# A change to a kernel

A Trainium2 kernel in raw Bass. Each change is traced through the code before it is run; then its result is given, and at the end why.

## The inputs

From the reference program:

~~~python
kernel_name = 'mk_metaformer_d1_conv_nchw384_r4_fc019b'
~~~

The reference program's inputs, by name, type and shape:

~~~text
x: float32 [1, 96, 48, 48]
L0_conv_w_qkv: float32 [288, 96]
L0_conv_b_qkv: float32 [288]
L0_conv_w_dw: float32 [288, 1, 3, 3]
L0_conv_b_dw: float32 [288]
L0_conv_w_proj: float32 [96, 96]
L0_conv_b_proj: float32 [96]
L0_conv_temperature: float32 [8, 1, 1]
L0_conv_a1: float32 [1]
L0_conv_a2: float32 [1]
L0_conv_a3: float32 [1]
L0_conv_a4: float32 [1]
L0_ffn_gate_w: float32 [96, 4]
L0_ffn_gate_b: float32 [4]
L0_ffn_w1: float32 [4, 96, 384]
L0_ffn_b1: float32 [4, 384]
L0_ffn_w2: float32 [4, 384, 96]
L0_ffn_b2: float32 [4, 96]
~~~

## The kernel

This version passes the check below. Parts that the changes do not touch are left out, as marked.

~~~python
import concourse.bass as bass
from concourse import mybir
from contextlib import ExitStack
F32 = mybir.dt.float32
F32R = mybir.dt.float32r
BF16 = mybir.dt.bfloat16
I32 = mybir.dt.int32
ALU = mybir.AluOpType
ACT = mybir.ActivationFunctionType
AX = mybir.AxisListType
C = 96
IMG = 48
TOK = IMG * IMG
POOL = IMG // 2
PIX = POOL * POOL
PAD = POOL + 2
HEADS = 8
DH = C // HEADS
KEEP = (DH // 2, DH * 2 // 3, DH * 3 // 4, DH * 4 // 5)
E = 4
HID = 4 * C
HT = HID // 128
NH = E * HT
CH = 384
NCH = TOK // CH
TPC = CH // 128
NT = TOK // 128
# ... lines 28 to 34 stand in the diff
HP = PIX // 2
P_QKV = 0
# ... lines 37 to 43 stand in the diff
P_B2 = P_A + 4
P_END = P_B2 + E
K_ID = 0
K_BLK = K_ID + 128
# ... lines 48 to 55 stand in the diff
        def sb(name, shape, dt=F32):
            return ctx.enter_context(nc.sbuf_tensor(name, shape, dt))
        def sem(name):
            return ctx.enter_context(nc.semaphore(name))
        psum = ctx.enter_context(nc.psum_tensor("psum", [128, 8 * BANK], F32))
        def bank(b, rows=C, cols=BANK, at=0):
            return psum[0:rows, b * BANK + at:b * BANK + at + cols]
        xs = sb("xs", [C, TOK])
        pars = sb("pars", [C + 1, P_END])
        cst = sb("cst", [128, K_END])
        ident = cst[:, K_ID:K_ID + 128]
        ident_b = sb("ident_b", [128, 128], BF16)
        sel_b = sb("sel_b", [128, E * C], BF16)
        sels = sb("sels", [3 * E, E * C])
        gate_r = sb("gate_r", [C + 1, 2 * E], F32R)
        w1s = sb("w1s", [C + 1, E * HID])
        w1_hi = sb("w1_hi", [C + 1, E * HID], F32R)
        w1_lo = sb("w1_lo", [C + 1, E * HID], F32R)
        w2s = sb("w2s", [128, NH * C])
        w2_hi = sb("w2_hi", [128, NH * C], F32R)
        w2_lo = sb("w2_lo", [128, NH * C], F32R)
        xT = sb("xT", [128, NT * C])
# ... lines 78 to 100 stand in the diff
        sc_blk = sb("sc_blk", [C, C])
        sc = sb("sc", [C, DH])
        nmax = sb("nmax", [C, 1])
        ex = sb("ex", [C, DH])
        above = sb("above", [C, DH * DH])
        equal = sb("equal", [C, DH * DH])
        rank = sb("rank", [C, DH])
# ... lines 108 to 113 stand in the diff
        go = sb("go", [C, PIX])
        pr = sb("pr", [C, PIX])
        g8 = sb("g8", [128, NT * 2 * E])
        vprod = sb("vprod", [C, 2 * PIX])
        gs = sb("gs", [128, NT * E])
        gm = sb("gm", [128, NT])
        ge = sb("ge", [128, NT * E])
# ... lines 121 to 123 left out
        gparts = sb("gparts", [128, NT * 3 * E], BF16)
        gateT = sb("gateT", [128, TOK], BF16)
        gb = sb("gb", [C, 2 * CH])
        hf = sb("hf", [128, 2 * 2 * CH])
        h_hi = sb("h_hi", [128, HB * 2 * CH], F32R)
        h_lo = sb("h_lo", [128, HB * 2 * CH], F32R)
        yg = sb("yg", [C, 2 * CH])
        x_in = sem("x_in")
        xt_in = [sem(f"xt_in{i}") for i in range(2)]
# ... lines 133 to 149 stand in the diff
        kconv_done, k_ready = sem("kconv_done"), sem("k_ready")
        qtap_done, qconv_done = sem("qtap_done"), sem("qconv_done")
        vprod_done, v_ready = sem("vprod_done"), sem("v_ready")
        ssq_done, rnorm_done = sem("ssq_done"), sem("rnorm_done")
        qkT_done, qkT_copied = sem("qkT_done"), sem("qkT_copied")
        rk_spread, score_done = sem("rk_spread"), sem("score_done")
# ... lines 156 to 163 stand in the diff
        l1_done, gelu_done, h_split, l2_done = sem("l1_done"), sem("gelu_done"), sem("h_split"), sem("l2_done")
        gb_done, gb_copied, y_gated, acc_done = sem("gb_done"), sem("gb_copied"), sem("y_gated"), sem("acc_done")
        out_done = sem("out_done")
        block = ctx.enter_context(nc.Block())
        def padded(g):
            return pooled[:, g * PAD * PAD:(g + 1) * PAD * PAD].rearrange("p (a b) -> p a b", b=PAD)
        def tap(g, t, r0=0, rows=POOL):
            dy, dx = divmod(t, 3)
# ... lines 172 to 177 stand in the diff
        def _(sp):
            hw = NT // 2 * C
            sp.dma_start(xT[:, 0:hw], xt[:, 0:hw]).then_inc(xt_in[0], 16)
            sp.dma_start(pars[:, :], par).then_inc(par_in, 16)
            sp.dma_start(w1s[0:C, :].rearrange("p (e h) -> p e h", e=E),
                         w1.rearrange("e d h -> d e h")).then_inc(w1_in, 16)
            sp.dma_start(w1s[C:C + 1, :], b1).then_inc(w1_in, 16)
            sp.dma_start(w2s[:, :].rearrange("p (j d) -> p j d", d=C),
                         w2.rearrange("e (t p) d -> p (e t) d", p=128)).then_inc(w2_in, 16)
            with sp.Fori(0, NCH) as c:
                sp.wait_ge(acc_done, c * E + E)
                sp.dma_start(out[:, bass.ds(c * CH, CH)], cols(xs, c)).then_inc(out_done, 16)
# ... lines 190 to 230 stand in the diff
                    if e:
                        pool.wait_ge(acc_done, c * E + e)
                    pool.tensor_tensor(cols(xs, c), cols(xs, c), cols(yg, e % 2), ALU.add).then_inc(acc_done, 1)
        @block.scalar
        def _(act):
            hw = NT // 2 * C
            act.dma_start(cst[:, :], const).then_inc(cst_in, 16)
            act.dma_start(xT[:, hw:], xt[:, hw:]).then_inc(xt_in[1], 16)
            act.dma_start(sels[:, :], sel).then_inc(sel_in, 16)
            act.dma_start(xs[:, :], x).then_inc(x_in, 16)
# ... lines 241 to 252 stand in the diff
                                   bias=pars[0:C, P_BDW + 2:P_BDW + 3]).then_inc(vprod_done, 1)
                else:
                    if t >= 3:
# ... lines 256 to 283 stand in the diff
                act.wait_ge(av_done, b + 1)
                act.activation(go[:, b * HP:(b + 1) * HP], bank(6 + b, cols=HP), ACT.Gelu).then_inc(gelu_o, 1)
            for b in range(2):
# ... lines 287 to 306 stand in the diff
                    if not (first and p < 2):
                        act.wait_ge(h_split, 2 * (c * NPAIR + p - 1))
                    act.activation(cols(hf, p % 2, 2 * CH).rearrange("p (j n) -> p j n", n=CH),
# ... lines 310 to 316 stand in the diff
                            act.activation(gateT[0:3 * E, b * 768:(b + 1) * 768],
# ... lines 318 to 324 stand in the diff
            with act.Fori(1, NCH) as c:
                chunk(c)
            for q in range(NPAIR - LAG, NPAIR):
                gates(NCH - 1, q)
        @block.vector
        def _(dve):
            chain = [0]
            def link(ins):
# ... lines 333 to 345 stand in the diff
                    z = slice(half * NT // 2, (half + 1) * NT // 2)
                    for k in tiles:
                        ready(k)
                        ins = dve.bn_stats(stats[:, k * 6:(k + 1) * 6], src(k))
                    link(ins)
                    for k in tiles:
                        ins = dve.bn_aggr(mv[:, 2 * k:2 * k + 2], stats[:, k * 6:(k + 1) * 6])
# ... lines 353 to 377 stand in the diff
                for b in range(2):
                    o = grid(qkc[:, b * HP:(b + 1) * HP])
                    i = tap(0, t, b * POOL // 2, POOL // 2)
                    if t == 0:
                        ins = dve.tensor_scalar(o, i, w, pars[0:C, P_BDW:P_BDW + 1], ALU.mult, ALU.add)
                    else:
                        dve.wait_ge(qtap_done, 2 * (t - 1) + b + 1)
                        ins = dve.scalar_tensor_tensor(o, i, w, o, ALU.mult, ALU.add)
# ... lines 386 to 392 stand in the diff
            link(dve.tensor_tensor(rk_blk[:, :], bank(1, cols=C), cst[0:C, K_BLK:K_BLK + C], ALU.mult))
            dve.wait_ge(score_done, 1)
            link(dve.scalar_tensor_tensor(sc_blk[:, :], bank(0, cols=C), rqt[:, 0:1], rk_blk[:, :], ALU.mult, ALU.mult))
            link(dve.tensor_reduce(sc[:, :], sc_blk[:, :].rearrange("p (h d) -> p d h", d=DH), AX.X, ALU.add))
            dve.tensor_reduce(nmax[:, :], sc[:, :], AX.X, ALU.max, negate=True).then_inc(nmax_done, 1)
# ... lines 398 to 404 left out
            link(dve.tensor_reduce(rank[:, :], sq3(above), AX.X, ALU.add))
            dve.wait_ge(exp_done, 1)
            for i, k in enumerate(KEEP):
                ins = dve.scalar_tensor_tensor(kept[:, i * DH:(i + 1) * DH], rank[:, :], float(k), ex[:, :],
                                               ALU.is_lt, ALU.mult, accum_out=ksum[:, i:i + 1])
# ... lines 410 to 419 stand in the diff
                              ALU.mult).then_inc(att_ready, 1)
# ... lines 421 to 447 stand in the diff
                link(dve.reciprocal(gm[:, :], gm[:, :]))
                link(dve.tensor_tensor(g3(gs), g3(ge), per_e(gm), ALU.mult))
                g4 = lambda t: t[:, :].rearrange("p (t i j) -> p t i j", i=E, j=E)
                gother = g3(gs).unsqueeze(2).broadcast_to([128, NT, E, E])
                gown = g3(gs).unsqueeze(3).broadcast_to([128, NT, E, E])
# ... lines 453 to 460 left out
                link(dve.tensor_scalar(gm[:, :], gm[:, :], 1e-9, None, ALU.add))
                link(dve.reciprocal(gm[:, :], gm[:, :]))
                link(dve.tensor_tensor(g3(gate), g3(gate), per_e(gm), ALU.mult))
                part = gparts[:, :].rearrange("p (t k e) -> p t k e", k=3, e=E)
                link(dve.tensor_copy(part[:, :, 0], g3(gate)))
# ... lines 466 to 481 stand in the diff
                    dve.wait_ge(gelu_done, n + 1)
                    if not (first and p < HB):
                        dve.wait_ge(l2_done, 2 * (n - HB + 1))
                    h = cols(hf, p % 2, 2 * CH)
                    hi, lo = cols(h_hi, p % HB, 2 * CH), cols(h_lo, p % HB, 2 * CH)
# ... lines 487 to 496 stand in the diff
            with dve.Fori(1, NCH) as c:
                chunk(c)
            for q in range(NPAIR - LAG, NPAIR):
# ... lines 500 to 534 stand in the diff
                    at = g * PIX + b * HP + t * C
                    ins = pe.transpose(bank(4 + 2 * g + b, cols=C, at=t * C), qkc[:, at:at + C], ident[0:C, 0:C])
                ins.then_inc(qkT_done, 1)
            pe.wait_ge(pool_done, 18)
# ... lines 539 to 555 stand in the diff
            pe.wait_ge(v_ready, 8)
            for b in range(2):
                pe.matmul(bank(6 + b, cols=HP), attT[:, :], vc[:, b * HP:(b + 1) * HP],
                          start=True, stop=True).then_inc(av_done, 1)
            for b in range(2):
# ... lines 561 to 634 stand in the diff
            for q in range(NPAIR - LAG, NPAIR):
                second_product(NCH - 1, q)
def _constants():
    import numpy as np
# ... lines 639 to 681 left out
~~~

## The check

Each version is built for the chip and then run in the instruction-level simulator with its race detector on. The run must end, and the outputs must be finite and agree with the reference within bounds. A version can fail by a data race, a semaphore race, a deadlock, NaN or inf, wrong values, a read of memory that it has not written, or a refusal by the build. The simulator fills memory that was never written with NaN and refuses most reads of bytes that still belong to an earlier tile. The race detector takes semaphore waits and drains, with what follows from them, as order. Queue order serves between TensorE's matmuls and transposes, except in the row-tile case below; on another engine it does not order a compute instruction's write after an earlier compute instruction's read, whatever the distance. It also counts as data races, when nothing orders them, two engines on one PSUM bank and 32-partition quadrant, reads included; two matmuls from different row tiles of one tiling mode into one bank and quadrant; and two Pool instructions in which different Q7 cores both read or both write the same 16 partitions, the cores being counted from each operand's start partition. A wait on an engine's compute instruction covers its earlier compute instructions. Most reads of SBUF or PSUM bytes last written under another tensor's name are refused, padding included.

## Change 1, to the kernel above

~~~diff
--- before.py
+++ after.py
@@ -28,7 +28,9 @@
 HALF = NCH // 2
 NPAIR = NH // 2
 LAG = 2
-GATE_STEP = 2
+IDLE = (0, 0, 0, 0, 0, 0, 0, 0)
+BY_SCALAR = (1, 4)
+QKV_BANKS = (0, 1, 2, 3, 6, 7)
 HB = 3
 BANK = 512
 TB = PIX // C
@@ -37,7 +39,8 @@
 P_PROJ = P_QKV + 3 * C
 P_GATE = P_PROJ + C
 P_DW = P_GATE + E
-P_BDW = P_DW + 27
+P_SPLIT = P_DW + 27
+P_BDW = P_SPLIT
 P_BPROJ = P_BDW + 3
 P_TEMP = P_BPROJ + 1
 P_A = P_TEMP + 1
@@ -48,8 +51,11 @@
 K_TRI = K_BLK + C
 K_TRIE = K_TRI + DH * DH
 K_END = K_TRIE + E * E
-def last_pair(e):
-    return (HT * e + HT - 1) // 2
+QKV_ORDER = [(g, c) for half in range(2) for g in (2, 1, 0) for c in range(half * HALF, (half + 1) * HALF)]
+def finished(q, first):
+    if first:
+        return {3: (0, 1), 4: (2,), 5: (3,)}.get(q, ())
+    return tuple(e for e in range(E) if (HT * e + HT - 1) // 2 == q)
 def build(nc, x, xt, par, b1, w1, w2, const, sel, out):
     ctx = ExitStack()
     with ctx:
@@ -78,23 +84,32 @@
         xnT = sb("xnT", [128, NT * C])
         stats = sb("stats", [128, NT * 6])
         mv = sb("mv", [128, NT * 2])
-        xn = sb("xn", [C + 1, TOK])
+        xn = sb("xn", [C, TOK])
         xn_hi = sb("xn_hi", [C + 1, TOK], F32R)
         xn_lo = sb("xn_lo", [C + 1, TOK], F32R)
         var = sb("var", [128, NT])
         seed = sb("seed", [128, NT])
         nhalf = sb("nhalf", [128, NT])
         newton = sb("newton", [128, NT])
+        newton2 = sb("newton2", [128, NT])
+        nmr = sb("nmr", [128, NT])
         pooled = sb("pooled", [C, 3 * PAD * PAD])
         qkc = sb("qkc", [C, 2 * PIX])
         qkT = sb("qkT", [C, 2 * PIX])
         vc = sb("vc", [C, PIX])
-        diag = sb("diag", [C, 9 * C])
+        par_hi = sb("par_hi", [C + 1, P_SPLIT], F32R)
+        par_lo = sb("par_lo", [C + 1, P_SPLIT], F32R)
+        diag_hi = sb("diag_hi", [C, 9 * C], F32R)
+        diag_lo = sb("diag_lo", [C, 9 * C], F32R)
+        kp_hi = sb("kp_hi", [C, PAD * PAD], F32R)
+        kp_lo = sb("kp_lo", [C, PAD * PAD], F32R)
+        idle_b = sb("idle_b", [128, BANK], BF16)
         sqj = sb("sqj", [C, PIX])
         ssq = sb("ssq", [C, 2])
         n2 = sb("n2", [C, 2])
         n2h = sb("n2h", [C, 2])
         n2t = sb("n2t", [C, 2])
+        n2u = sb("n2u", [C, 2])
         rnorm = sb("rnorm", [C, 2])
         rqt = sb("rqt", [C, 1])
         rk_blk = sb("rk_blk", [C, C])
@@ -108,6 +123,7 @@
         kept = sb("kept", [C, 4 * DH])
         ksum = sb("ksum", [C, 4])
         coef = sb("coef", [C, 4])
+        scaled = sb("scaled", [C, 4 * DH])
         att = sb("att", [C, DH])
         att_blk = sb("att_blk", [C, C])
         attT = sb("attT", [C, C])
@@ -133,17 +149,17 @@
         sel_in = sem("sel_in")
         par_in, cst_in, w1_in, w2_in = sem("par_in"), sem("cst_in"), sem("w1_in"), sem("w2_in")
         ones_set = sem("ones_set")
-        rows_set = sem("rows_set")
+        idle_set = sem("idle_set")
+        par_split = sem("par_split")
+        kp_split = sem("kp_split")
         lastrow_set = sem("lastrow_set")
         ident_set = sem("ident_set")
         diag_set = sem("diag_set")
         sel_set = sem("sel_set")
         w_split = sem("w_split")
         dve_chain = sem("dve_chain")
-        act_chain = sem("act_chain")
-        pool_chain = sem("pool_chain")
         ln = [{n: sem(f"ln{i}_{n}") for n in
-               ("stats", "normed", "turned", "xn")} for i in range(2)]
+               ("rstd", "by_vector", "by_scalar", "turned", "hi", "lo")} for i in range(2)]
         x2T_done = sem("x2T_done")
         gate_split = sem("gate_split")
         qkv_done, pool_done = sem("qkv_done"), sem("pool_done")
@@ -156,8 +172,7 @@
         nmax_done, exp_done = sem("nmax_done"), sem("exp_done")
         att_ready, attT_done, attT_copied = sem("att_ready"), sem("attT_done"), sem("attT_copied")
         av_done, gelu_o, proj_done, proj_ready = sem("av_done"), sem("gelu_o"), sem("proj_done"), sem("proj_ready")
-        x2_ready = sem("x2_ready")
-        split_hi, split_lo = sem("split_hi"), sem("split_lo")
+        x2_ready = [sem("x2_ready_vector"), sem("x2_ready_gpsimd")]
         gscore_done, gscore_copied, gsub_done, gexp_done, gparts_done = (
             sem("gscore_done"), sem("gscore_copied"), sem("gsub_done"), sem("gexp_done"), sem("gparts_done"))
         gT_done, gT_copied = sem("gT_done"), sem("gT_copied")
@@ -172,6 +187,15 @@
             return padded(g)[:, r0 + dy:r0 + dy + rows, dx:dx + POOL]
         def grid(ap):
             return ap.rearrange("p (a b) -> p a b", b=POOL)
+        def turn_bank(i, c):
+            return c % 2 if i == 1 and c < HALF else 4 + c % 2
+        def tap_of(t, ap, b):
+            dy, dx = divmod(t, 3)
+            r = b * POOL // 2 + dy
+            return ap[:, :].rearrange("p (a b) -> p a b", b=PAD)[:, r:r + POOL // 2, dx:dx + POOL]
+        def x2_views(b, y):
+            xv = xs[:, b * TOK // 2:(b + 1) * TOK // 2].rearrange("p (a y b x) -> p y a b x", y=2, b=POOL, x=2)
+            return xv[:, y], grid(pr[:, b * HP:(b + 1) * HP]).unsqueeze(3).broadcast_to([C, POOL // 2, POOL, 2])
         def cols(ap, c, n=CH):
             return ap[:, bass.ds(c * n, n)]
         @block.sync
@@ -190,41 +214,58 @@
             sp.wait_ge(out_done, 16 * NCH)
         @block.gpsimd
         def _(pool):
-            chain = [0]
-            def link(ins):
-                chain[0] += 1
-                ins.then_inc(pool_chain, 1)
-                pool.wait_ge(pool_chain, chain[0])
+            def low(dst, src, hi, done):
+                return pool.tensor_tensor(dst, src, hi.bitcast(F32), ALU.subtract).then_inc(done, 1)
             pool.memset(pooled[:, :], 0.0).then_inc(ones_set, 1)
-            pool.memset(gateT[:, :].bitcast(F32), 0.0).then_inc(ones_set, 1)
-            pool.wait_ge(par_in, 16)
-            pool.wait_ge(cst_in, 16)
-            for t in range(9):
-                pool.tensor_scalar(diag[:, t * C:(t + 1) * C], ident[0:C, 0:C],
-                                   pars[0:C, P_DW + 9 + t:P_DW + 10 + t], None, ALU.mult).then_inc(diag_set, 1)
-            pool.memset(sel_b[:, :].bitcast(F32), 0.0).then_inc(sel_set, 1)
-            pool.wait_ge(sel_set, 1)
-            pool.wait_ge(sel_in, 16)
-            pool.tensor_copy(sel_b[0:3 * E, :], sels[:, :]).then_inc(sel_set, 1)
-            pool.wait_ge(sel_set, 2)
-            pool.wait_ge(gate_split, 1)
-            pool.tensor_tensor(gate_r[:, E:2 * E], pars[:, P_GATE:P_GATE + E], gate_r[:, 0:E].bitcast(F32),
-                               ALU.subtract).then_inc(gate_split, 1)
-            pool.wait_ge(gate_split, 2)
+            pool.wait_ge(ones_set, 1)
             pool.memset(xn_hi[C:C + 1, :].bitcast(F32), 1.0).then_inc(lastrow_set, 1)
             pool.memset(xn_lo[C:C + 1, :].bitcast(F32), 0.0).then_inc(lastrow_set, 1)
             pool.wait_ge(lastrow_set, 2)
+            pool.wait_ge(par_in, 16)
+            pool.wait_ge(par_split, 1)
+            low(par_lo[:, :], pars[:, 0:P_SPLIT], par_hi[:, :], par_split)
+            pool.wait_ge(par_split, 2)
+            pool.wait_ge(cst_in, 16)
+            for c in range(NCH):
+                pool.wait_ge(ln[0]["hi"], c + 1)
+                low(cols(xn_lo, c)[0:C], cols(xn, c), cols(xn_hi, c)[0:C], ln[0]["lo"])
+                for t in range(3 * c, 3 * c + 3):
+                    src, dst = ((par_hi, diag_hi), (par_lo, diag_lo))[t // 9]
+                    w = P_DW + 9 + t % 9
+                    pool.tensor_scalar(dst[:, t % 9 * C:(t % 9 + 1) * C], ident[0:C, 0:C],
+                                       src[0:C, w:w + 1].bitcast(F32), None, ALU.mult).then_inc(diag_set, 1)
+            pool.wait_ge(kp_split, 1)
+            low(kp_lo[:, :], pooled[:, PAD * PAD:2 * PAD * PAD], kp_hi[:, :], kp_split)
             for t in range(1, 9):
                 pool.wait_ge(vprod_done, t + 1)
                 if t >= 2:
                     pool.wait_ge(v_ready, t - 1)
                 pool.tensor_tensor(vc[:, :], vc[:, :], vprod[:, (t % 2) * PIX:(t % 2 + 1) * PIX],
                                    ALU.add).then_inc(v_ready, 1)
-            pool.wait_ge(v_ready, 8)
             pool.wait_ge(w_split, 2)
-            pool.tensor_tensor(w1_lo[:, :], w1s[:, :], w1_hi[:, :].bitcast(F32), ALU.subtract).then_inc(w_split, 1)
-            pool.tensor_tensor(w2_lo[:, :], w2s[:, :], w2_hi[:, :].bitcast(F32), ALU.subtract).then_inc(w_split, 1)
+            low(w1_lo[:, :], w1s[:, :], w1_hi[:, :], w_split)
+            pool.wait_ge(w_split, 3)
+            low(w2_lo[:, :], w2s[:, :], w2_hi[:, :], w_split)
             pool.wait_ge(w_split, 4)
+            pool.wait_ge(gate_split, 1)
+            low(gate_r[:, E:2 * E], pars[:, P_GATE:P_GATE + E], gate_r[:, 0:E], gate_split)
+            pool.wait_ge(gate_split, 2)
+            pool.wait_ge(x_in, 16)
+            pool.wait_ge(proj_ready, 2)
+            for y in range(2):
+                xv, pv = x2_views(1, y)
+                pool.tensor_tensor(xv, xv, pv, ALU.add).then_inc(x2_ready[1], 1)
+            for c in range(NCH):
+                pool.wait_ge(ln[1]["hi"], c + 1)
+                low(cols(xn_lo, c)[0:C], cols(xn, c), cols(xn_hi, c)[0:C], ln[1]["lo"])
+            pool.wait_ge(ln[1]["lo"], NCH)
+            pool.memset(gateT[:, :].bitcast(F32), 0.0).then_inc(ones_set, 1)
+            pool.memset(sel_b[:, :].bitcast(F32), 0.0).then_inc(sel_set, 1)
+            pool.wait_ge(sel_set, 1)
+            pool.wait_ge(ones_set, 2)
+            pool.wait_ge(sel_in, 16)
+            pool.tensor_copy(sel_b[0:3 * E, :], sels[:, :]).then_inc(sel_set, 1)
+            pool.wait_ge(sel_set, 2)
             for c in range(NCH):
                 for e in range(E):
                     pool.wait_ge(y_gated, c * E + e + 1)
@@ -241,12 +282,26 @@
             act.wait_ge(cst_in, 16)
             act.activation(ident_b[:, :], ident, ACT.Copy).then_inc(ident_set, 1)
             act.wait_ge(par_in, 16)
+            act.activation(par_hi[:, :], pars[:, 0:P_SPLIT], ACT.Copy).then_inc(par_split, 1)
             act.activation(gate_r[:, 0:E], pars[:, P_GATE:P_GATE + E], ACT.Copy).then_inc(gate_split, 1)
-            for c in range(NCH):
-                act.wait_ge(ln[0]["turned"], c + 1)
-                act.activation(cols(xn, c)[0:C], bank(4 + c % 2, cols=CH), ACT.Copy).then_inc(ln[0]["xn"], 1)
-            act.wait_ge(pool_done, 6)
-            for t in range(9):
+            def normalise(i, c, src):
+                act.wait_ge(ln[i]["rstd"], c // HALF + 1)
+                for k in range(c * TPC, (c + 1) * TPC):
+                    act.activation(xnT[:, k * C:(k + 1) * C], src(k), ACT.Identity, scale=seed[:, k:k + 1],
+                                   bias=nmr[:, k:k + 1]).then_inc(ln[i]["by_scalar"], 1)
+            def take(i, c):
+                act.wait_ge(ln[i]["turned"], c + 1)
+                act.activation(cols(xn_hi, c)[0:C], bank(turn_bank(i, c), cols=CH), ACT.Copy)
+                act.activation(cols(xn, c), bank(turn_bank(i, c), cols=CH), ACT.Copy).then_inc(ln[i]["hi"], 1)
+            for half in range(2):
+                normalise(0, BY_SCALAR[half], lambda k: xT[:, k * C:(k + 1) * C])
+                for c in range(half * HALF, (half + 1) * HALF):
+                    take(0, c)
+            act.wait_ge(w1_in, 32)
+            act.activation(w1_hi[:, :], w1s[:, :], ACT.Copy).then_inc(w_split, 1)
+            act.wait_ge(w2_in, 16)
+            act.activation(w2_hi[:, :], w2s[:, :], ACT.Copy).then_inc(w_split, 1)
+            def v_product(t):
                 w = pars[0:C, P_DW + 18 + t:P_DW + 19 + t]
                 if t == 0:
                     act.activation(grid(vc[:, :]), tap(2, t), ACT.Identity, scale=w,
@@ -256,28 +311,29 @@
                         act.wait_ge(v_ready, t - 2)
                     act.activation(grid(vprod[:, (t % 2) * PIX:(t % 2 + 1) * PIX]), tap(2, t), ACT.Copy,
                                    scale=w).then_inc(vprod_done, 1)
-                if t == 2:
-                    act.wait_ge(w1_in, 32)
-                    act.activation(w1_hi[:, :], w1s[:, :], ACT.Copy).then_inc(w_split, 1)
-                if t == 4:
-                    act.wait_ge(w2_in, 16)
-                    act.activation(w2_hi[:, :], w2s[:, :], ACT.Copy).then_inc(w_split, 1)
+            act.wait_ge(pool_done, 12)
+            v_product(0)
+            v_product(1)
+            act.wait_ge(pool_done, 15)
+            act.activation(kp_hi[:, :], pooled[:, PAD * PAD:2 * PAD * PAD], ACT.Copy).then_inc(kp_split, 1)
+            for t in range(2, 7):
+                v_product(t)
             for b in range(2):
                 act.wait_ge(kconv_done, b + 1)
                 act.activation(qkc[:, PIX + b * HP:PIX + (b + 1) * HP], bank(2 + b, cols=HP), ACT.Identity,
                                bias=pars[0:C, P_BDW + 1:P_BDW + 2]).then_inc(k_ready, 1)
             act.wait_ge(k_ready, 2)
             act.activation(sqj[:, :], qkc[:, PIX:], ACT.Square, accum_out=ssq[:, 1:2]).then_inc(ssq_done, 1)
-            for b in range(2):
-                act.wait_ge(qkT_done, b + 1)
-                act.activation(qkT[:, PIX + b * HP:PIX + (b + 1) * HP], bank(6 + b, cols=HP),
-                               ACT.Copy).then_inc(qkT_copied, 1)
+            act.wait_ge(ssq_done, 1)
             act.wait_ge(qconv_done, 2)
-            act.wait_ge(ssq_done, 1)
             act.activation(sqj[:, :], qkc[:, 0:PIX], ACT.Square, accum_out=ssq[:, 0:1]).then_inc(ssq_done, 1)
-            for b in range(2):
-                act.wait_ge(qkT_done, b + 3)
-                act.activation(qkT[:, b * HP:(b + 1) * HP], bank(4 + b, cols=HP), ACT.Copy).then_inc(qkT_copied, 1)
+            for g in (1, 0):
+                for b in range(2):
+                    act.wait_ge(qkT_done, 2 * (1 - g) + b + 1)
+                    act.activation(qkT[:, g * PIX + b * HP:g * PIX + (b + 1) * HP],
+                                   bank(4 + 2 * g + b, cols=HP), ACT.Copy).then_inc(qkT_copied, 1)
+            v_product(7)
+            v_product(8)
             act.wait_ge(nmax_done, 1)
             act.activation(ex[:, :], sc[:, :], ACT.Exp, bias=nmax[:, 0:1]).then_inc(exp_done, 1)
             for b in range(2):
@@ -287,20 +343,17 @@
                 act.wait_ge(proj_done, b + 1)
                 act.activation(pr[:, b * HP:(b + 1) * HP], bank(b, cols=HP), ACT.Identity,
                                bias=pars[0:C, P_BPROJ:P_BPROJ + 1]).then_inc(proj_ready, 1)
-            for c in range(NCH):
-                act.wait_ge(ln[1]["turned"], c + 1)
-                act.activation(cols(xn_hi, c)[0:C], bank(c % 2, cols=CH), ACT.Copy).then_inc(split_hi, 1)
-            act.wait_ge(gscore_done, 1)
-            act.activation(g8[:, :], bank(4, 128, NT * 2 * E), ACT.Copy).then_inc(gscore_copied, 1)
-            act.wait_ge(gsub_done, 1)
-            act.activation(ge[:, :], gs[:, :], ACT.Exp).then_inc(gexp_done, 1)
-            def gates(c, q):
-                for e in range(E):
-                    if last_pair(e) == q:
-                        act.wait_ge(gb_done, c * E + e + 1)
-                        if not (isinstance(c, int) and c == 0 and e < 2):
-                            act.wait_ge(y_gated, c * E + e - 1)
-                        act.activation(cols(gb, e % 2), bank(6 + e % 2, cols=CH), ACT.Copy).then_inc(gb_copied, 1)
+            x2_tile = lambda k: bank(2 + k // TPC, 128, C, at=k % TPC * C)
+            normalise(1, BY_SCALAR[0], x2_tile)
+            for c in range(HALF):
+                take(1, c)
+            normalise(1, BY_SCALAR[1], x2_tile)
+            def gates(c, q, first=False):
+                for e in finished(q, first):
+                    act.wait_ge(gb_done, c * E + e + 1)
+                    if not (first and e < 2):
+                        act.wait_ge(y_gated, c * E + e - 1)
+                    act.activation(cols(gb, e % 2), bank(6 + e % 2, cols=CH), ACT.Copy).then_inc(gb_copied, 1)
             def chunk(c, first=False):
                 for p in range(NPAIR):
                     act.wait_ge(l1_done, c * NPAIR + p + 1)
@@ -310,7 +363,16 @@
                                    psum[:, (p % 2) * 2 * BANK:(p % 2 + 1) * 2 * BANK]
                                    .rearrange("p (j n) -> p j n", n=BANK)[:, :, 0:CH],
                                    ACT.Gelu).then_inc(gelu_done, 1)
-                    if first and p == GATE_STEP:
+                    if first and p == 0:
+                        for d in range(HALF, NCH):
+                            take(1, d)
+                    if first and p == 2:
+                        act.wait_ge(gscore_done, 1)
+                        act.activation(g8[:, :], bank(7, 128, NT * 2 * E), ACT.Copy).then_inc(gscore_copied, 1)
+                    if first and p == 3:
+                        act.wait_ge(gsub_done, 1)
+                        act.activation(ge[:, :], gs[:, :], ACT.Exp).then_inc(gexp_done, 1)
+                    if first and p == 4:
                         act.wait_ge(ones_set, 2)
                         for b in range(3):
                             act.wait_ge(gT_done, b + 1)
@@ -318,7 +380,7 @@
                                            psum[0:3 * E, (6 + b % 2) * BANK:(6 + b % 2) * BANK + 384].bitcast(BF16),
                                            ACT.Copy).then_inc(gT_copied, 1)
                     if p >= LAG:
-                        gates(c, p - LAG)
+                        gates(c, p - LAG, first)
                     elif not first:
                         gates(c - 1, p - LAG + NPAIR)
             chunk(0, True)
@@ -333,13 +395,18 @@
                 chain[0] += 1
                 ins.then_inc(dve_chain, 1)
                 dve.wait_ge(dve_chain, chain[0])
-            def rsqrt(y, v, nh, t):
+            def rsqrt(y, v, nh, t, u):
+                dve.tensor_scalar(nh, v, -0.5, None, ALU.mult)
                 link(dve.tensor_scalar(y.bitcast(I32), v.bitcast(I32), -0.5, 1597463007.0, ALU.mult, ALU.add))
-                link(dve.tensor_scalar(nh, v, -0.5, None, ALU.mult))
-                for _ in range(3):
-                    link(dve.tensor_tensor(t, y, y, ALU.mult))
-                    link(dve.tensor_tensor(t, t, nh, ALU.mult))
-                    link(dve.scalar_tensor_tensor(y, t, 1.5, y, ALU.add, ALU.mult))
+                link(dve.tensor_tensor(t, y, y, ALU.mult))
+                link(dve.tensor_tensor(t, t, nh, ALU.mult))
+                dve.scalar_tensor_tensor(y, t, 1.5, y, ALU.add, ALU.mult)
+                link(dve.scalar_tensor_tensor(u, t, 1.5, t, ALU.add, ALU.mult))
+                link(dve.scalar_tensor_tensor(t, t, 1.5, u, ALU.add, ALU.mult))
+                link(dve.scalar_tensor_tensor(y, t, 1.5, y, ALU.add, ALU.mult))
+                link(dve.tensor_tensor(t, y, y, ALU.mult))
+                link(dve.tensor_tensor(t, t, nh, ALU.mult))
+                return dve.scalar_tensor_tensor(y, t, 1.5, y, ALU.add, ALU.mult)
             def ln_vector(i, eps, src, ready):
                 for half in range(2):
                     tiles = range(half * NT // 2, (half + 1) * NT // 2)
@@ -353,25 +420,24 @@
                     link(ins)
                     link(dve.tensor_scalar(var[:, z], mv[:, :].rearrange("p (t k) -> p t k", k=2)[:, z, 1], eps,
                                            None, ALU.add))
-                    rsqrt(seed[:, z], var[:, z], nhalf[:, z], newton[:, z])
+                    link(rsqrt(seed[:, z], var[:, z], nhalf[:, z], newton[:, z], newton2[:, z]))
+                    dve.scalar_tensor_tensor(nmr[:, z], mv[:, :].rearrange("p (t k) -> p t k", k=2)[:, z, 0], -1.0,
+                                             seed[:, z], ALU.mult, ALU.mult).then_inc(ln[i]["rstd"], 1)
                     for k in tiles:
-                        dve.tensor_scalar(xnT[:, k * C:(k + 1) * C], src(k), mv[:, 2 * k:2 * k + 1],
-                                          seed[:, k:k + 1], ALU.subtract, ALU.mult).then_inc(ln[i]["normed"], 1)
+                        if k // TPC not in BY_SCALAR:
+                            dve.tensor_scalar(xnT[:, k * C:(k + 1) * C], src(k), mv[:, 2 * k:2 * k + 1],
+                                              seed[:, k:k + 1], ALU.subtract, ALU.mult).then_inc(ln[i]["by_vector"], 1)
             def x_arrives(k):
                 if k % (NT // 2) == 0:
                     dve.wait_ge(xt_in[k // (NT // 2)], 16)
-            dve.memset(xn[C:C + 1, :], 1.0).then_inc(rows_set, 1)
+            dve.memset(idle_b[:, :].bitcast(F32), 0.0).then_inc(idle_set, 1)
             ln_vector(0, 1e-6, lambda k: xT[:, k * C:(k + 1) * C], x_arrives)
-            n = 0
             dve.wait_ge(ones_set, 1)
-            for g in (2, 1, 0):
-                for c in range(NCH):
-                    dve.wait_ge(qkv_done, n + 1)
-                    src = bank((6, 7, 0, 1)[n % 4], cols=CH).rearrange(
-                        "p (a y b x) -> p a b y x", y=2, b=POOL, x=2)
-                    dve.tensor_reduce(padded(g)[:, 1 + 4 * c:5 + 4 * c, 1:1 + POOL], src, AX.XY,
-                                      ALU.max).then_inc(pool_done, 1)
-                    n += 1
+            for n, (g, c) in enumerate(QKV_ORDER):
+                dve.wait_ge(qkv_done, n + 1)
+                src = bank(QKV_BANKS[n % 6], cols=CH).rearrange("p (a y b x) -> p a b y x", y=2, b=POOL, x=2)
+                dve.tensor_reduce(padded(g)[:, 1 + 4 * c:5 + 4 * c, 1:1 + POOL], src, AX.XY,
+                                  ALU.max).then_inc(pool_done, 1)
             dve.wait_ge(pool_done, 18)
             for t in range(9):
                 w = pars[0:C, P_DW + t:P_DW + t + 1]
@@ -386,7 +452,7 @@
                     ins.then_inc(qtap_done if t < 8 else qconv_done, 1)
             dve.wait_ge(ssq_done, 2)
             link(dve.tensor_scalar(n2[:, :], ssq[:, :], 1e-24, None, ALU.max))
-            rsqrt(rnorm[:, :], n2[:, :], n2h[:, :], n2t[:, :])
+            link(rsqrt(rnorm[:, :], n2[:, :], n2h[:, :], n2t[:, :], n2u[:, :]))
             dve.tensor_tensor(rqt[:, :], rnorm[:, 0:1], pars[0:C, P_TEMP:P_TEMP + 1], ALU.mult).then_inc(rnorm_done, 1)
             dve.wait_ge(rnorm_done, 1)
             dve.wait_ge(rk_spread, 1)
@@ -410,10 +476,10 @@
             link(ins)
             link(dve.reciprocal(coef[:, :], ksum[:, :]))
             link(dve.tensor_tensor(coef[:, :], coef[:, :], pars[0:C, P_A:P_A + 4], ALU.mult))
-            link(dve.tensor_scalar(att[:, :], kept[:, 0:DH], coef[:, 0:1], None, ALU.mult))
-            for i in range(1, 4):
-                link(dve.scalar_tensor_tensor(att[:, :], kept[:, i * DH:(i + 1) * DH], coef[:, i:i + 1], att[:, :],
-                                              ALU.mult, ALU.add))
+            by_k = lambda t: t[:, :].rearrange("p (k d) -> p k d", d=DH)
+            link(dve.tensor_tensor(by_k(scaled), by_k(kept), coef[:, :].unsqueeze(2).broadcast_to([C, 4, DH]),
+                                   ALU.mult))
+            link(dve.tensor_reduce(att[:, :], scaled[:, :].rearrange("p (k d) -> p d k", d=DH), AX.X, ALU.add))
             dve.tensor_tensor(att_blk[:, :].rearrange("p (h d) -> p h d", d=DH),
                               att[:, :].unsqueeze(1).broadcast_to([C, HEADS, DH]),
                               cst[0:C, K_BLK:K_BLK + C].rearrange("p (h d) -> p h d", d=DH),
@@ -421,27 +487,22 @@
             dve.wait_ge(attT_done, 1)
             dve.tensor_copy(attT[:, :], bank(4, cols=C)).then_inc(attT_copied, 1)
             dve.wait_ge(x_in, 16)
-            for b in range(2):
-                dve.wait_ge(proj_ready, b + 1)
-                xv = xs[:, b * TOK // 2:(b + 1) * TOK // 2].rearrange("p (a y b x) -> p y a b x", y=2, b=POOL, x=2)
-                pv = grid(pr[:, b * HP:(b + 1) * HP]).unsqueeze(3).broadcast_to([C, POOL // 2, POOL, 2])
-                for y in range(2):
-                    dve.tensor_tensor(xv[:, y], xv[:, y], pv, ALU.add).then_inc(x2_ready, 1)
+            dve.wait_ge(proj_ready, 1)
+            for y in range(2):
+                xv, pv = x2_views(0, y)
+                dve.tensor_tensor(xv, xv, pv, ALU.add).then_inc(x2_ready[0], 1)
             def x2_arrives(k):
                 if k % TPC == 0:
                     dve.wait_ge(x2T_done, k // TPC + 1)
             ln_vector(1, 1e-5, lambda k: bank(2 + k // TPC, 128, C, at=k % TPC * C), x2_arrives)
-            for c in range(NCH):
-                dve.wait_ge(split_hi, c + 1)
-                dve.tensor_tensor(cols(xn_lo, c)[0:C], bank(c % 2, cols=CH), cols(xn_hi, c)[0:C].bitcast(F32),
-                                  ALU.subtract).then_inc(split_lo, 1)
             g3 = lambda t: t[:, :].rearrange("p (t e) -> p t e", e=E)
             per_e = lambda t: t[:, :].unsqueeze(2).broadcast_to([128, NT, E])
             g8v = g8[:, :].rearrange("p (t k e) -> p t k e", k=2, e=E)
-            dve.wait_ge(gscore_copied, 1)
-            link(dve.tensor_tensor(g3(gs), g8v[:, :, 0], g8v[:, :, 1], ALU.add))
-            link(dve.tensor_reduce(gm[:, :], g3(gs), AX.X, ALU.max))
-            dve.tensor_tensor(g3(gs), g3(gs), per_e(gm), ALU.subtract).then_inc(gsub_done, 1)
+            def score_steps():
+                dve.wait_ge(gscore_copied, 1)
+                link(dve.tensor_tensor(g3(gs), g8v[:, :, 0], g8v[:, :, 1], ALU.add))
+                link(dve.tensor_reduce(gm[:, :], g3(gs), AX.X, ALU.max))
+                dve.tensor_tensor(g3(gs), g3(gs), per_e(gm), ALU.subtract).then_inc(gsub_done, 1)
             def gate_steps():
                 dve.wait_ge(gexp_done, 1)
                 link(dve.tensor_reduce(gm[:, :], g3(ge), AX.X, ALU.add))
@@ -466,16 +527,15 @@
                 link(dve.tensor_tensor(g3(gs), g3(gate), part[:, :, 0], ALU.subtract))
                 link(dve.tensor_copy(part[:, :, 1], g3(gs)))
                 dve.tensor_tensor(part[:, :, 2], g3(gs), part[:, :, 1], ALU.subtract).then_inc(gparts_done, 1)
-            def outputs(c, q):
-                for e in range(E):
-                    if last_pair(e) == q:
-                        dve.wait_ge(l2_done, c * NH + (e + 1) * HT)
-                        dve.wait_ge(gb_copied, c * E + e + 1)
-                        if not (isinstance(c, int) and c == 0 and e < 2):
-                            dve.wait_ge(acc_done, c * E + e - 1)
-                        dve.scalar_tensor_tensor(cols(yg, e % 2), bank(4 + e % 2, cols=CH),
-                                                 pars[0:C, P_B2 + e:P_B2 + e + 1], cols(gb, e % 2),
-                                                 ALU.add, ALU.mult).then_inc(y_gated, 1)
+            def outputs(c, q, first=False):
+                for e in finished(q, first):
+                    dve.wait_ge(l2_done, c * NH + (e + 1) * HT)
+                    dve.wait_ge(gb_copied, c * E + e + 1)
+                    if not (first and e < 2):
+                        dve.wait_ge(acc_done, c * E + e - 1)
+                    dve.scalar_tensor_tensor(cols(yg, e % 2), bank(4 + e % 2, cols=CH),
+                                             pars[0:C, P_B2 + e:P_B2 + e + 1], cols(gb, e % 2),
+                                             ALU.add, ALU.mult).then_inc(y_gated, 1)
             def chunk(c, first=False):
                 for p in range(NPAIR):
                     n = c * NPAIR + p
@@ -487,10 +547,12 @@
                     dve.tensor_copy(hi, h).then_inc(h_split, 1)
                     dve.wait_ge(h_split, 2 * n + 1)
                     dve.tensor_tensor(lo, h, hi.bitcast(F32), ALU.subtract).then_inc(h_split, 1)
-                    if first and p == 1:
+                    if first and p == 2:
+                        score_steps()
+                    if first and p == 3:
                         gate_steps()
                     if p >= LAG:
-                        outputs(c, p - LAG)
+                        outputs(c, p - LAG, first)
                     elif not first:
                         outputs(c - 1, p - LAG + NPAIR)
             chunk(0, True)
@@ -500,35 +562,54 @@
                 outputs(NCH - 1, q)
         @block.tensor
         def _(pe):
-            def turn_back(i, banks, read):
-                for c in range(NCH):
-                    if c >= 2:
-                        pe.wait_ge(read, c - 1)
-                    for t in range(TPC):
-                        k = c * TPC + t
-                        pe.wait_ge(ln[i]["normed"], k + 1)
-                        ins = pe.transpose(bank(banks[c % 2], cols=128, at=t * 128), xnT[:, k * C:(k + 1) * C], ident)
-                    ins.then_inc(ln[i]["turned"], 1)
+            def idle(n, b):
+                for _ in range(n):
+                    pe.matmul(bank(b, 128), idle_b[:, 0:128], idle_b[:, :], start=True, stop=True)
+            def turn_back(i, c):
+                if c >= 2:
+                    pe.wait_ge(ln[i]["hi"], c - 1)
+                which = "by_scalar" if c in BY_SCALAR else "by_vector"
+                before = sum((d in BY_SCALAR) == (c in BY_SCALAR) for d in range(c)) * TPC
+                for t in range(TPC):
+                    k = c * TPC + t
+                    pe.wait_ge(ln[i][which], before + t + 1)
+                    ins = pe.transpose(bank(turn_bank(i, c), cols=128, at=t * 128), xnT[:, k * C:(k + 1) * C], ident)
+                ins.then_inc(ln[i]["turned"], 1)
+            def three(o, w_hi, w_lo, m_hi, m_lo, start=True, stop=True):
+                pe.matmul(o, w_hi, m_hi, start=start, stop=False)
+                pe.matmul(o, w_lo, m_hi, start=False, stop=False)
+                return pe.matmul(o, w_hi, m_lo, start=False, stop=stop)
+            pe.wait_ge(idle_set, 1)
+            idle(IDLE[0], 3)
             pe.wait_ge(cst_in, 16)
-            turn_back(0, (4, 5), ln[0]["xn"])
-            pe.wait_ge(par_in, 16)
-            pe.wait_ge(rows_set, 1)
-            n = 0
-            for g in (2, 1, 0):
-                for c in range(NCH):
-                    if n < NCH:
-                        pe.wait_ge(ln[0]["xn"], c + 1)
-                    if n >= 4:
-                        pe.wait_ge(pool_done, n - 3)
-                    pe.matmul(bank((6, 7, 0, 1)[n % 4], cols=CH), pars[:, P_QKV + g * C:P_QKV + (g + 1) * C],
-                              cols(xn, c), start=True, stop=True).then_inc(qkv_done, 1)
-                    n += 1
-            pe.wait_ge(pool_done, 12)
-            pe.wait_ge(diag_set, 9)
+            for n, (g, c) in enumerate(QKV_ORDER):
+                if n % 9 == 0:
+                    for d in range(c, c + HALF):
+                        turn_back(0, d)
+                        if n == 0:
+                            idle(IDLE[1], 3)
+                    pe.wait_ge(par_split, 2)
+                    pe.wait_ge(lastrow_set, 2)
+                if g == 2:
+                    pe.wait_ge(ln[0]["lo"], c + 1)
+                if n >= 6:
+                    pe.wait_ge(pool_done, n - 5)
+                w = slice(P_QKV + g * C, P_QKV + (g + 1) * C)
+                three(bank(QKV_BANKS[n % 6], cols=CH), par_hi[:, w], par_lo[:, w], cols(xn_hi, c),
+                      cols(xn_lo, c)).then_inc(qkv_done, 1)
+            pe.wait_ge(pool_done, 16)
+            pe.wait_ge(diag_set, 18)
+            pe.wait_ge(kp_split, 1)
             for b in range(2):
                 for t in range(9):
-                    ins = pe.matmul(bank(2 + b, cols=HP), diag[:, t * C:(t + 1) * C],
-                                    tap(1, t, b * POOL // 2, POOL // 2), start=(t == 0), stop=(t == 8))
+                    d = slice(t * C, (t + 1) * C)
+                    pe.matmul(bank(2 + b, cols=HP), diag_hi[:, d], tap_of(t, kp_hi, b), start=(t == 0), stop=False)
+                    pe.matmul(bank(2 + b, cols=HP), diag_lo[:, d], tap_of(t, kp_hi, b), start=False, stop=False)
+            pe.wait_ge(kp_split, 2)
+            for b in range(2):
+                for t in range(9):
+                    ins = pe.matmul(bank(2 + b, cols=HP), diag_hi[:, t * C:(t + 1) * C], tap_of(t, kp_lo, b),
+                                    start=False, stop=(t == 8))
                 ins.then_inc(kconv_done, 1)
             def turn(g, b):
                 for t in range(TB // 2):
@@ -539,17 +620,21 @@
             for b in range(2):
                 pe.wait_ge(k_ready, b + 1)
                 turn(1, b)
+            idle(IDLE[2], 1)
             for b in range(2):
                 pe.wait_ge(qconv_done, b + 1)
                 turn(0, b)
+            idle(IDLE[3], 1)
             pe.wait_ge(qkT_copied, 4)
             for j in range(TB):
                 ins = pe.matmul(bank(0, cols=C), qkT[:, j * C:(j + 1) * C], qkT[:, PIX + j * C:PIX + (j + 1) * C],
                                 start=(j == 0), stop=(j == TB - 1))
             ins.then_inc(score_done, 1)
+            idle(IDLE[7], 5)
             pe.wait_ge(rnorm_done, 1)
             pe.matmul(bank(1, cols=C), rnorm[:, 1:2].broadcast_to([C, C]), ident[0:C, 0:C],
                       start=True, stop=True).then_inc(rk_spread, 1)
+            idle(IDLE[4], 5)
             pe.wait_ge(att_ready, 1)
             pe.transpose(bank(4, cols=C), att_blk[:, :], ident[0:C, 0:C]).then_inc(attT_done, 1)
             pe.wait_ge(attT_copied, 1)
@@ -561,74 +646,81 @@
                 pe.wait_ge(gelu_o, b + 1)
                 pe.matmul(bank(b, cols=HP), pars[0:C, P_PROJ:P_PROJ + C], go[:, b * HP:(b + 1) * HP],
                           start=True, stop=True).then_inc(proj_done, 1)
+            idle(IDLE[5], 2)
             for c in range(NCH):
-                pe.wait_ge(x2_ready, 2 * (c // HALF + 1))
+                pe.wait_ge(x2_ready[c // HALF], 2)
                 for t in range(TPC):
                     k = c * TPC + t
                     ins = pe.transpose(bank(2 + c, 128, C, at=t * C), xs[:, k * 128:(k + 1) * 128], ident[0:C, 0:C])
                 ins.then_inc(x2T_done, 1)
-            turn_back(1, (0, 1), split_lo)
-            pe.wait_ge(split_lo, NCH)
-            pe.wait_ge(lastrow_set, 2)
-            pe.wait_ge(gate_split, 2)
-            for k in range(NT):
-                w = slice(k * 128, (k + 1) * 128)
-                pe.matmul(bank(4, 128, 2 * E, at=k * 2 * E), xn_hi[:, w], gate_r[:, :], start=True, stop=False,
-                          skip_group_check=True)
-                ins = pe.matmul(bank(4, 128, E, at=k * 2 * E), xn_lo[:, w], gate_r[:, 0:E], start=False, stop=True,
-                                skip_group_check=True)
-            ins.then_inc(gscore_done, 1)
+            idle(IDLE[6], 0)
+            for c in range(HALF):
+                turn_back(1, c)
+            def gate_scores():
+                pe.wait_ge(ln[1]["lo"], NCH)
+                pe.wait_ge(gate_split, 2)
+                for k in range(NT):
+                    w = slice(k * 128, (k + 1) * 128)
+                    pe.matmul(bank(7, 128, 2 * E, at=k * 2 * E), xn_hi[:, w], gate_r[:, :], start=True, stop=False,
+                              skip_group_check=True)
+                    ins = pe.matmul(bank(7, 128, E, at=k * 2 * E), xn_lo[:, w], gate_r[:, 0:E], start=False,
+                                    stop=True, skip_group_check=True)
+                ins.then_inc(gscore_done, 1)
+            def turn_gates():
+                pe.wait_ge(gparts_done, 1)
+                for b in range(3):
+                    if b == 2:
+                        pe.wait_ge(gT_copied, 1)
+                    dst = psum[0:3 * E, (6 + b % 2) * BANK:(6 + b % 2) * BANK + 384].bitcast(BF16)
+                    for t in range(6):
+                        k = b * 6 + t
+                        ins = pe.transpose(dst[:, t * 128:(t + 1) * 128],
+                                           gparts[:, k * 3 * E:(k + 1) * 3 * E], ident_b[:, :])
+                    ins.then_inc(gT_done, 1)
+            pe.wait_ge(ln[1]["hi"], HALF)
+            pe.wait_ge(ln[1]["lo"], 1)
             pe.wait_ge(w_split, 4)
             def first_product(c, p):
                 for j in (2 * p, 2 * p + 1):
-                    o = bank(2 * (p % 2) + j % 2, 128, CH)
                     w = slice(j * 128, (j + 1) * 128)
-                    pe.matmul(o, w1_hi[:, w], cols(xn_hi, c), start=True, stop=False)
-                    pe.matmul(o, w1_hi[:, w], cols(xn_lo, c), start=False, stop=False)
-                    ins = pe.matmul(o, w1_lo[:, w], cols(xn_hi, c), start=False, stop=True)
+                    ins = three(bank(2 * (p % 2) + j % 2, 128, CH), w1_hi[:, w], w1_lo[:, w], cols(xn_hi, c),
+                                cols(xn_lo, c))
                 ins.then_inc(l1_done, 1)
-            def second_product(c, q):
-                for e in range(E):
-                    if last_pair(e) == q:
-                        if not (isinstance(c, int) and c == 0 and e < 2):
-                            pe.wait_ge(gb_copied, c * E + e - 1)
-                        pe.matmul(bank(6 + e % 2, cols=CH), sel_b[:, e * C:(e + 1) * C], cols(gateT, c),
-                                  start=True, stop=True).then_inc(gb_done, 1)
+            def second_product(c, q, first=False):
+                for e in finished(q, first):
+                    if not (first and e < 2):
+                        pe.wait_ge(gb_copied, c * E + e - 1)
+                    pe.matmul(bank(6 + e % 2, cols=CH), sel_b[:, e * C:(e + 1) * C], cols(gateT, c),
+                              start=True, stop=True).then_inc(gb_done, 1)
                 pe.wait_ge(h_split, 2 * (c * NPAIR + q + 1))
                 for j in (2 * q, 2 * q + 1):
                     e, t = divmod(j, HT)
-                    if t == 0 and not (isinstance(c, int) and c == 0 and e < 2):
+                    if t == 0 and not (first and e < 2):
                         pe.wait_ge(y_gated, c * E + e - 1)
                     o = bank(4 + e % 2, cols=CH)
                     w = slice(j * C, (j + 1) * C)
                     at = (q % HB) * 2 * CH + (j % 2) * CH
-                    pe.matmul(o, w2_hi[:, w], h_hi[:, at:at + CH], start=(t == 0), stop=False)
-                    pe.matmul(o, w2_hi[:, w], h_lo[:, at:at + CH], start=False, stop=False)
-                    ins = pe.matmul(o, w2_lo[:, w], h_hi[:, at:at + CH], start=False, stop=(t == HT - 1))
+                    ins = three(o, w2_hi[:, w], w2_lo[:, w], h_hi[:, at:at + CH], h_lo[:, at:at + CH],
+                                start=(t == 0), stop=(t == HT - 1))
                     ins.then_inc(l2_done, 1)
             def chunk(c, first=False):
                 for p in range(NPAIR):
                     if not (first and p < 2):
                         pe.wait_ge(gelu_done, c * NPAIR + p - 1)
                     first_product(c, p)
+                    if first and p == 1:
+                        for d in range(HALF, NCH):
+                            turn_back(1, d)
+                        pe.wait_ge(ln[1]["hi"], NCH)
                     if p >= LAG:
-                        second_product(c, p - LAG)
+                        second_product(c, p - LAG, first)
                     elif not first:
                         second_product(c - 1, p - LAG + NPAIR)
-                    if first and p == GATE_STEP:
-                        pe.wait_ge(gparts_done, 1)
-                        for b in range(3):
-                            if b == 2:
-                                pe.wait_ge(gT_copied, 1)
-                            dst = psum[0:3 * E, (6 + b % 2) * BANK:(6 + b % 2) * BANK + 384].bitcast(BF16)
-                            for t in range(6):
-                                k = b * 6 + t
-                                ins = pe.transpose(dst[:, t * 128:(t + 1) * 128],
-                                                   gparts[:, k * 3 * E:(k + 1) * 3 * E], ident_b[:, :])
-                            ins.then_inc(gT_done, 1)
+                    if first and p == 2:
+                        gate_scores()
+                    if first and p == 4:
+                        turn_gates()
                         pe.wait_ge(gT_copied, 3)
-            pe.wait_ge(sel_set, 2)
-            pe.wait_ge(gsub_done, 1)
             chunk(0, True)
             with pe.Fori(1, NCH) as c:
                 chunk(c)
~~~

### Trace

1. Diff inventory, in order.
- Constants: IDLE (all zeros), BY_SCALAR = (1, 4), QKV_BANKS, P_SPLIT, QKV_ORDER, `finished(q, first)`.
- SBUF: xn loses a row; newton2, nmr, par_hi/lo, diag_hi/lo, kp_hi/lo, idle_b, n2u and scaled are added.
- Semaphores: ln becomes rstd/by_vector/by_scalar/turned/hi/lo; x2_ready becomes two; rows_set and the chain semaphores go.
- Helpers: `turn_bank`, `tap_of`, `x2_views`.
- Pool: memsets moved, splits, half of the x2 addition, and gateT and sel_b set up late.
- ACT: `normalise`, `take`, weight splits earlier, gate copies inside chunk 0.
- DVE: new rsqrt, nmr, the pooling order, `scaled`, half of x2, `score_steps`.
- PE: `idle`, `turn_back(i, c)`, `three`, QKV in F32R, k convolution in hi/lo, gate scores in bank 7, `turn_gates` at p == 4; `pe.wait_ge(sel_set, 2)` and the gsub_done wait are removed.

2. QKV banks. Does reuse outrun the pooling? Instruction n uses QKV_BANKS[n % 6]; for n = 6 the wait is pool_done 1, which frees bank 0. For n = 17 it is pool_done 12, freeing bank 7 from n = 11. The k convolution takes banks 2 and 3, last used by n = 14 and 15, and waits for pool_done 16. The transposes of q and k are followed by `pe.wait_ge(pool_done, 18)` only before the score part, but `turn` is called after the k_ready waits, beneath that line. Closed.

3. kp_hi. ACT waits for pool_done 15; the order is g2 1-3, g1 4-6, g0 7-9, g2 10-12, g1 13-15, so all of group 1 is in place. v_product(0) waits for 12, which completes group 2. Pool subtracts after kp_split 1, PE reads kp_lo after kp_split 2. diag_set reaches 18 from 6 chunks of 3. These are ordered.

4. First layer norm. DVE writes nmr and seed for tiles 0-8, rstd 1; ACT normalises c = 1 on rstd 1 and c = 4 on rstd 2. PE counts for c = 2: before = 3 (c = 0 only), so by_vector 4, 5, 6; for c = 4: before = 3, by_scalar 4 to 6. The counts fit. `take` writes xn_hi, then xn with the increment on the second; a wait on the latter covers the former. Bank 4 + c % 2 is reused at c = 2 after hi 1. Closed.

5. rsqrt. The unlinked `nh` write is followed by the linked y write, and the wait covers both. The unlinked y update is followed by linked u, then t rewritten after that wait. No stale access remains.

6. Second layer norm, banks. x2 tiles for chunk c stand in bank 2 + c, so chunk 3 is in bank 5, tiles 9, 10, 11 at columns 0, 96, 192. `turn_bank(1, c)` gives 0, 1, 0 for c = 0, 1, 2, and 5, 4, 5 for c = 3, 4, 5. Does the write of turned chunk 3 into bank 5 wait until DVE has stopped reading bank 5? In `turn_back(1, 3)`, which = by_vector and before = 6 (c = 0 and 2). At t = 0 the wait is by_vector 7, which is tile 9 alone. DVE's order in the second half is tiles 9, 10, 11, 15, 16, 17, so tile 10 (by_vector 8) and tile 11 (by_vector 9) are still to be read from bank 5, rows 0-127, while PE transposes tile 9 into bank 5, rows 0-95, columns 0-127.

7. Does another PE wait cover it? Before that point PE waits for hi HALF, lo 1 and w_split 4, then `first_product(0, 0)` and `(0, 1)`, then hi 2 inside turn_back. ACT runs `take(1, 0..2)` before `normalise(1, BY_SCALAR[1], ...)`, so hi 3 does not depend on rstd 2 or on DVE's reads of any tile of the second half. The only wait tied to those reads is by_vector 7. The DVE reads of tiles 10 and 11 thus have no order with the PE write, though timing may place them apart. The Trainium skill's PSUM page says a TensorE write and a VectorE read of the same bank and quadrant at one time is a collision. This is a bank conflict and an overlap of columns (96-127 belong to tile 10).

8. Other bank reuse there. Chunk 4 goes to bank 4, which held chunk 2; by DVE's order those reads precede by_vector 7, already waited for. Bank 3 (chunk 1, read by ACT) is rewritten by `first_product(0, 1)` after by_scalar 3. Gate scores in bank 7 follow the turning of chunk 5, so tiles 15-17 have been read. Closed.

9. sel_b. Who orders its writer with PE? Pool now does `pool.memset(gateT...)` (ones_set 2), then the sel_b memset (sel_set 1), then `tensor_copy(sel_b[0:3 * E, :], ...)` (sel_set 2). PE's removed line was the wait for sel_set 2, and no added PE line names sel_set. The first read is at p = 5: `finished(3, True)` is (0, 1), so `second_product(0, 3, True)` reads `sel_b[:, e * C:(e + 1) * C]`.

10. Could order arrive through another engine? PE waits for gT_copied 3; ACT got there after `act.wait_ge(ones_set, 2)`. That covers the gateT memset, which precedes both sel_b writes. The DVE path through gparts_done carries gscore and exp, with PE's ln lo wait behind it; lo comes before the sel_b writes on Pool. Pool's next increment that others await is acc_done, which comes after y_gated, hence after this read. No edge from sel_set 2 to PE exists. Timing probably has sel_b finished well before, as the DVE gate chain is long, so values may be right, but nothing orders the write and the read.

11. Remaining points. The gateT memset is covered for ACT, and PE reads after gT_copied 3. xn at norm 2 is rewritten by ACT after Pool's norm 1 reads, ordered through qkv, whose g == 2 trips waited for every lo. The first-trip gate order: e = 0, 1 at q = 3, e = 2 at q = 4 waits for gb_copied 1, given by ACT at gates(0, 3), which needs gb_done only; no cycle shows. IDLE trips are zero.

12. Weighing. Two accesses lack order on every schedule: the bank 5 write against DVE's reads of tiles 10 and 11, met first, and PE's read of sel_b against Pool's copy. Neither a refusal by the build nor a hang is seen ahead of them. The forecast is a data race reported by the detector.

Verdict before the run: it fails with a data race (chance of passing: 4 in 100).

### Result

The version failed with a data race.

~~~text
PsumBankConflict: PSUM bank conflict (core 0): PE WRITE(psum) and the earlier DVE READ(psum) both use PSUM bank 5, partitions 0-31, and nothing orders them: the earlier instruction is DVE instruction #216 and engine PE is only synchronized with DVE instructions through #214.
Prior Instruction I-815 : DVE TensorScalarPtr out=[dt.float32@xnT_set+1056:[[1728, 128], [1, 96]]] in=[dt.float32@psum_set+2752:[[4096, 128], [1, 96]], dt.float32@mv_set+22:[[36, 128], [1, 1]], dt.float32@seed_set+11:[[18, 128], [1, 1]]] op0=AluOpType.subtract reverse0=False op1=AluOpType.mult reverse1=False apply_transpose=False is_tensor_scalar_addr=False is_scalar_tensor_tensor=False is_tensor_tensor_scan=False negate_second_output=False  update:S[ln1_by_vector]++1
Current Instruction I-1303 :  PE Matmult wait:S[ln1_by_vector]>=7 out=[dt.float32@psum_set+2560:[[4096, 96], [1, 128]]] in=[dt.float32@cst_set:[[384, 128], [1, 128]], dt.float32@xnT_set+864:[[1728, 128], [1, 96]]] start_tensor_calc=True stop_tensor_calc=True is_transpose=True tile_size=(128, 128) tile_position=(0, 0) 
~~~

## Trying a fix

Steps 6 and 7 found it: PE I-1303 waits for `ln1_by_vector` 7, while DVE I-815 reads tile 11 (column 2752 of bank 5) and supplies increment 9. Chunk 3's turning needs 9 at once. Step 10's unordered `sel_b` read needs `sel_set` 2 as well.

~~~diff
--- before.py
+++ after.py
@@ -573,5 +573,5 @@
                 for t in range(TPC):
                     k = c * TPC + t
-                    pe.wait_ge(ln[i][which], before + t + 1)
+                    pe.wait_ge(ln[i][which], before + (TPC if i == 1 and c == HALF else t + 1))
                     ins = pe.transpose(bank(turn_bank(i, c), cols=128, at=t * 128), xnT[:, k * C:(k + 1) * C], ident)
                 ins.then_inc(ln[i]["turned"], 1)
@@ -722,4 +722,5 @@
                         turn_gates()
                         pe.wait_ge(gT_copied, 3)
+                        pe.wait_ge(sel_set, 2)
             chunk(0, True)
             with pe.Fori(1, NCH) as c:
~~~

Count 9 covers every DVE read of bank 5 before the first transpose; DVE reaches it without PE's later work. The `sel_set` wait precedes the first `sel_b` read at `p == 5`. Placed before `chunk(0, True)` it would deadlock, since Pool first needs hi 6, turned inside that chunk; at `p == 4` those turns are done. Main risk: a later fault or a value bound the first stop hid. Chance of passing: 88 in 100.

The patched version passed the check.

The run confirms that both waits can be met and that the check finds no further fault; the patched version was not run on a chip. The patch cures the fault: chunk 3's first two transposes no longer overlap DVE's remaining reads of bank 5, and from the end of `p == 4` PE has also waited for Pool's copy into `sel_b`. No run tested either hunk alone, so no run shows by itself that the `sel_b` read needs its wait. "column 2752 of bank 5" is wrong: 2752 counts `psum` columns, and within bank 5 it is 192.

## Why change 1 failed

A TensorE write into a PSUM bank must be ordered against another engine's reads in the same bank and 32-partition quadrant; a wait for the tile being moved covers that tile's read and what its engine did earlier, not the reads that follow it. Before the change `turn_back(1, (0, 1), split_lo)` wrote banks 0 and 1, which hold no x2 tiles, and `pe.wait_ge(sel_set, 2)` stood before `chunk(0, True)`.

The PSUM page says a TensorE write and a VectorE read in one bank and quadrant at once raise a hardware error and can return wrong data. A run on a chip could therefore end in that error or with wrong data if the two overlap; none was made.

The trace in hindsight. Steps 6 and 7 decided it.

Step 2 is false in "The transposes of q and k are followed by `pe.wait_ge(pool_done, 18)` only before the score part": that wait stands below the body of `turn` and before the calls `turn(1, b)` and `turn(0, b)`, as the step's next words say. Bank 7, pooled last at n = 17, is therefore free when `turn(1, 1)` writes it, and the step's conclusion holds. Step 1 overstates in "the chain semaphores go": `act_chain` and `pool_chain` go, and `dve_chain` stays.

The second fault, `sel_b` (steps 9 and 10), was not met in the failing run, which stopped earlier; it rests on the code.

To carry over. When one engine is to overwrite a PSUM bank that another engine reads, check that the order before the first write covers the other engine's last read in that bank and quadrant, not merely its read of the tile being moved.
